# A change to a kernel

A Trainium2 kernel in raw Bass. Each change is traced through the code before it is run; then its result is given, and at the end why.

## The inputs

From the reference program:

~~~python
kernel_name = 'mk_seq_preln_d1_jaxref_r4_aff5db'
_drawn_inputs = setup_inputs
def setup_inputs(seed: int=0):
    np.random.seed(seed)
    _w = jnp.asarray
    def _L0_attn_setup():
        import jax, jax.numpy as jnp
        import numpy as np
        WINDOW = 16
        B, S, E, H = (2, 512, 256, 16)
        HD = E // H
        def _blocked_mask(seq_len: int) -> jnp.ndarray:
            i = jnp.arange(seq_len)[:, None]
            j = jnp.arange(seq_len)[None, :]
            return (j <= i) & (j >= i - WINDOW)
        key = jax.random.key(seed)
        k1, k2, k3, k4, k5, k6 = jax.random.split(key, 6)
        input_embeddings = jax.random.normal(k1, (B, S, E), dtype=jnp.float32)
        token_ids = jax.random.randint(k2, (B, S), 0, 8000, dtype=jnp.int64)
        in_proj_weight = jax.random.normal(k3, (3 * E, E), dtype=jnp.float32) * 0.02
        in_proj_bias = jax.random.normal(k4, (3 * E,), dtype=jnp.float32) * 0.02
        out_proj_weight = jax.random.normal(k5, (E, E), dtype=jnp.float32) * 0.02
        out_proj_bias = jax.random.normal(k6, (E,), dtype=jnp.float32) * 0.02
        return {'input_embeddings': input_embeddings, 'token_ids': token_ids, 'in_proj_weight': in_proj_weight, 'in_proj_bias': in_proj_bias, 'out_proj_weight': out_proj_weight, 'out_proj_bias': out_proj_bias}
    _L0_attn_in = _L0_attn_setup()
    def _L0_ffn_setup():
        import jax, jax.numpy as jnp
        import numpy as np
        D_MODEL = 256
        key = jax.random.key(seed)
        k_x, k_w, k_a1, k_a2 = jax.random.split(key, 4)
        x = jax.random.normal(k_x, (4, 512, D_MODEL), dtype=jnp.float32)
        weight = jax.random.normal(k_w, (D_MODEL, D_MODEL), dtype=jnp.float32) * 0.02
        aux_weight1 = jax.random.normal(k_a1, (D_MODEL, D_MODEL), dtype=jnp.float32) * 0.02
        aux_weight2 = jax.random.normal(k_a2, (D_MODEL, D_MODEL), dtype=jnp.float32) * 0.02
        bias = jnp.zeros((D_MODEL,), dtype=jnp.float32)
        return {'x': x, 'weight': weight, 'aux_weight1': aux_weight1, 'aux_weight2': aux_weight2, 'bias': bias}
    _L0_ffn_in = _L0_ffn_setup()
    _d = {'L0_attn_input_embeddings': _L0_attn_in['input_embeddings'], 'L0_attn_token_ids': _L0_attn_in['token_ids'], 'L0_attn_in_proj_weight': _L0_attn_in['in_proj_weight'], 'L0_attn_in_proj_bias': _L0_attn_in['in_proj_bias'], 'L0_attn_out_proj_weight': _L0_attn_in['out_proj_weight'], 'L0_attn_out_proj_bias': _L0_attn_in['out_proj_bias'], 'L0_ffn_weight': _L0_ffn_in['weight'], 'L0_ffn_aux_weight1': _L0_ffn_in['aux_weight1'], 'L0_ffn_aux_weight2': _L0_ffn_in['aux_weight2'], 'L0_ffn_bias': _L0_ffn_in['bias']}
    _x0 = _d['L0_attn_input_embeddings']
    _d['L0_attn_input_embeddings'] = jax.random.normal(jax.random.fold_in(jax.random.key(seed), 1), (4, 2048, 256), dtype=_x0.dtype)
    del _x0
    return _d
def setup_inputs(seed=0):
    import zlib
    import numpy as np
    out = dict(_drawn_inputs(seed))
    spreads = {'L0_ffn_bias': (0.0, 2.0)}
    factors = {'L0_attn_in_proj_weight': 8.0,
     'L0_attn_in_proj_bias': 8.0,
     'L0_attn_out_proj_weight': 8.0,
     'L0_attn_out_proj_bias': 12.593,
     'L0_ffn_weight': 8.0,
     'L0_ffn_aux_weight1': 8.0,
     'L0_ffn_aux_weight2': 8.0}
    for name, (base, spread) in spreads.items():
        noise = np.random.default_rng([zlib.crc32(name.encode()), seed]).standard_normal(out[name].shape)
        drawn = base * np.exp(spread * noise) if base else spread * noise
        out[name] = jnp.asarray(drawn.astype(out[name].dtype))
    for name, factor in factors.items():
        out[name] = (out[name] * factor).astype(out[name].dtype)
    return out
~~~

## The kernel

This version passes the check below. Parts that the changes do not touch are left out, as marked.

~~~python
from collections import namedtuple
from contextlib import ExitStack
from itertools import count
import concourse.bass as bass
from concourse import mybir
F32 = mybir.dt.float32
BF16 = mybir.dt.bfloat16
F16 = mybir.dt.float16
I32 = mybir.dt.int32
ALU = mybir.AluOpType
ACT = mybir.ActivationFunctionType
AX = mybir.AxisListType
P = 128
BATCH, SEQ, EMB, HEADS = 4, 2048, 256, 16
HD = EMB // HEADS
WINDOW = 16
EPS = 1e-5
CHUNK = 512
CPB = SEQ // CHUNK
NCH = BATCH * CPB
TPC = CHUNK // P
HALVES = EMB // P
KBS = SEQ // P
HG = 4
PAIRS = BATCH * HALVES
# ... lines 26 to 31 left out
FAST_K = (0, 1, 0)
FAST_DOT = len(FAST_Q) * HD
FAST_ROWS = FAST_DOT + 1
HALF_P = P // 2
PASS_HEADS = HEADS // HALVES
QUADS = PASS_HEADS // 2
KEYS = HALF_P
KBLOCKS = SEQ // KEYS
KPC = CHUNK // KEYS
# ... lines 41 to 62 left out
FAST_BAND = KEYS + WINDOW
# ... lines 64 to 71 left out
def bass_preln_layer(nc, x, w_qkv_t, b_qk, b_v, b_v_sides, w_o_t, b_o, w1_t, a1_t, a2, b_f, out):
    q_parts = nc.dram_tensor("q_parts", (PAIRS, 2, P, SEQ), F16, kind="Internal").ap()
    k_parts = nc.dram_tensor("k_parts", (PAIRS, 2, P, SEQ), F16, kind="Internal").ap()
    guard_keys = nc.dram_tensor("guard_keys", (1, HEADS // 2, SEQ), F16, kind="Internal").ap()
    row_inverse = nc.dram_tensor("row_inverse", (HEADS, CHUNK), F32, kind="Internal").ap()
    q_exact = nc.dram_tensor("q_exact", (PAIRS, PARTS, P, SEQ), BF16, kind="Internal").ap()
    k_exact = nc.dram_tensor("k_exact", (PAIRS, PARTS, P, SEQ), BF16, kind="Internal").ap()
    row_guards = nc.dram_tensor("row_guards", (PAIRS, PARTS, HEADS // HALVES, SEQ), BF16, kind="Internal").ap()
    v_ones = nc.dram_tensor("v_ones", (PAIRS, 2, P, KBS, HG * 2 * HD), F32, kind="Internal").ap()
    context = nc.dram_tensor("context", (PAIRS, P, SEQ), F32, kind="Internal").ap()
    with ExitStack() as ctx:
        def sb(name, shape, dt=F32):
            return ctx.enter_context(nc.sbuf_tensor(name, shape, dt))
        def sem(name):
            return ctx.enter_context(nc.semaphore(name))
        keep = {
            "ident": sb("ident", [P, P]),
            "w_qkv": sb("w_qkv", [P, HALVES, 3 * EMB]),
# ... lines 90 to 96 left out
            "half_power": sb("half_power", [HEADS, 1]),
            "eps": sb("eps", [P, TPC]),
            "head_of": sb("head_of", [P, HALVES, 2 * HEADS], BF16),
            "zeros": sb("zeros", [HEADS, CHUNK], F16),
            "worst": sb("worst", [HEADS, 3, BATCH]),
# ... lines 102 to 105 left out
        with ExitStack() as fast:
            def fast_sb(name, shape, dt=F32):
                return fast.enter_context(nc.sbuf_tensor(name, shape, dt))
            lay = {
                "qs": fast_sb("qs", [P, HEADS // 2, CHUNK], F16),
                "ks": fast_sb("ks", [P, HEADS // 2, SEQ], F16),
                "vs": [fast_sb(f"vs{i}", [P, V_SIZE]) for i in range(2)],
                "guard": fast_sb("guard", [HEADS, CHUNK], F16),
                "qs_in": [sem(f"qs_in{hg}") for hg in range(HALVES)],
            }
            first_batch(nc, keep, lay, x, w_qkv_t, b_qk, b_v_sides, q_parts, k_parts, guard_keys)
            stream(nc, keep, lay, x, w_o_t, b_o, b_f, w1_t, a1_t, a2, q_parts, k_parts, row_inverse, out)
        exact(nc, keep, x, b_v, q_exact, k_exact, row_guards, v_ones, context, out)
def load_queries(sp, lay, step, hg, q_parts):
    b, qc = divmod(step, CPB)
    for e in range(2):
        for r in range(len(FAST_Q)):
            rows = slice(e * HALF_P + r * HD, e * HALF_P + (r + 1) * HD)
# ... lines 124 to 132 stand in the diff
                sp.wait_ge(scored, at + n)
            rows = slice(e * HALF_P + r * HD, e * HALF_P + (r + 1) * HD)
            src = k_parts[b * HALVES + hg, FAST_K[r], :, tokens].rearrange("(u e d) t -> e d u t", e=2, d=HD)[e]
            sp.dma_start(lay["ks"][rows, hg * QUADS:(hg + 1) * QUADS, tokens], src).then_inc(lay["qs_in"][hg], 16)
def load_guards(sp, lay, hg, guard):
    for e in range(2):
        row = e * HALF_P + FAST_DOT
        sp.dma_start(lay["qs"][row:row + 1, hg * QUADS:(hg + 1) * QUADS],
                     guard[hg * PASS_HEADS + e:(hg + 1) * PASS_HEADS:2]).then_inc(lay["qs_in"][hg], 16)
def loads_until(step):
    return 16 * (6 * (step + 1) + (6 * CPB + 2) * (step // CPB + 1))
def first_batch(nc, keep, lay, x, w_qkv_t, b_qk, b_v_sides, q_parts, k_parts, guard_keys):
    with ExitStack() as ctx:
        def sb(name, shape, dt=F32):
            return ctx.enter_context(nc.sbuf_tensor(name, shape, dt))
        def bank(name, shape):
            return ctx.enter_context(nc.psum_tensor(name, shape, F32))
        def sem(name):
            return ctx.enter_context(nc.semaphore(name))
        ident, w_qkv, bias_qk, head_of = keep["ident"], keep["w_qkv"], keep["bias_qk"], keep["head_of"]
        vs = lay["vs"][0]
        guard_row = sb("guard_row", [HEADS // 2, SEQ], F16)
        xin = sb("xin", [P, CPB, TPC, EMB])
        stats = sb("stats", [P, TPC, 6])
        mean_var = sb("mean_var", [P, TPC, 2])
# ... lines 158 to 168 stand in the diff
        shift = sb("shift", [HEADS, 1])
        guard = lay["guard"]
        ps_turn = [bank("ps_turn1", [P, CHUNK]), bank("ps_turn0", [P, CHUNK])]
        ps_norm = ps_turn[1]
        ps_qk = bank("ps_qk", [P, 4, CHUNK])
        ps_v = bank("ps_v", [P, KPC, P])
        bias_qk_in = sem("bias_qk_in")
        w_qkv_in = sem("w_qkv_in")
# ... lines 177 to 181 left out
        x_in = [sem(f"x_in{cc}") for cc in range(CPB)]
# ... lines 183 to 186 left out
        xn_done = sem("xn_done")
        turned = sem("turned")
        turn_copied = sem("turn_copied")
        qk_ready = sem("qk_ready")
        qk_copied = sem("qk_copied")
        squared = sem("squared")
# ... lines 193 to 195 left out
        v_ready = sem("v_ready")
        v_copied = sem("v_copied")
        norms_ready = sem("norms_ready")
        norms_copied = sem("norms_copied")
        max_done = sem("max_done")
# ... lines 201 to 204 left out
        guard_done = sem("guard_done")
        parts_out = [sem("parts_out0"), sem("parts_out1")]
        x_tiles = x.rearrange("(c t p) e -> c p t e", t=TPC, p=P)
        block = ctx.enter_context(nc.Block())
        @block.sync
        def _(sp):
            sp.dma_start(xin[:, 0], x_tiles[0]).then_inc(x_in[0], 16)
            sp.dma_start(w_qkv[:], w_qkv_t.rearrange("(h p) n -> p h n", p=P)).then_inc(w_qkv_in, 16)
            sp.dma_start(bias_qk[:], b_qk).then_inc(bias_qk_in, 16)
            for cc in range(1, CPB):
                sp.dma_start(xin[:, cc], x_tiles[cc]).then_inc(x_in[cc], 16)
            for side in range(2):
                sp.dma_start(keep["bias_v"][side * HALF_P:(side + 1) * HALF_P],
                             b_v_sides[side].partition_broadcast(HALF_P)).then_inc(bias_v_in, 16)
            sp.wait_ge(cleared, 1)
            sp.dma_start(guard_keys[0], guard_row[:]).then_inc(guard_row_out, 16)
            sp.wait_ge(guard_row_out, 16)
            for e in range(2):
                row = e * HALF_P + FAST_DOT
# ... lines 224 to 233 stand in the diff
                    dst = (q_parts, k_parts)[j // 2]
                    sp.dma_start(dst[j % 2, :, :, cc * CHUNK:(cc + 1) * CHUNK].rearrange("a p t -> p a t"),
                                 parts[:, cc % 2, j]).then_inc(parts_out[cc % 2], 16)
                if cc:
# ... lines 238 to 247 stand in the diff
            pool.memset(keep["eps"][:], EPS).then_inc(consts, 1)
            pool.memset(ident[:], 0.0).then_inc(consts, 1)
            pool.wait_ge(consts, 3)
            pool.affine_select(out=ident[:], in_=ident[:], compare_op=ALU.not_equal, fill=1.0, base=0,
                               pattern=[[-1, P]], channel_multiplier=1).then_inc(consts, 1)
            def rsqrt(c):
                pool.wait_ge(stats_done, c + 1)
                pool.tensor_tensor(var_eps[:], mean_var[:, :, 1], keep["eps"][:], ALU.add).then_inc(eps_added, 1)
                pool.wait_ge(eps_added, c + 1)
                pool.tensor_tensor(rstd[:], var_eps[:], keep["minus_half"][:], ALU.pow).then_inc(rstd_done, 1)
            def set_ones(buffer, count):
                columns = lay["vs"][buffer][:, 0:KBLOCKS * V_ROW].rearrange("p (n d) -> p n d", d=V_COLS)
                pool.memset(columns[:, :, HD:V_COLS], 1.0).then_inc(cleared, 1)
                pool.memset(lay["vs"][buffer][:, KBLOCKS * V_ROW:], 1.0).then_inc(cleared, 1)
# ... lines 262 to 267 left out
            pool.memset(head_of[:], 1.0).then_inc(consts, 1)
            pool.wait_ge(consts, 5)
            pool.affine_select(out=head_of[:], in_=head_of[:], compare_op=ALU.is_ge, fill=0.0, base=0,
                               pattern=[[P, HALVES], [-HD, 2 * HEADS]], channel_multiplier=1).then_inc(consts, 1)
            pool.wait_ge(consts, 6)
            pool.affine_select(out=head_of[:], in_=head_of[:], compare_op=ALU.is_ge, fill=0.0, base=HD - 1,
                               pattern=[[-P, HALVES], [HD, 2 * HEADS]], channel_multiplier=-1).then_inc(consts, 1)
# ... lines 275 to 284 left out
            for side in range(2):
                half = keep["allowed"][side * HALF_P:(side + 1) * HALF_P]
# ... lines 287 to 292 left out
            pool.wait_ge(max_done, 2)
            pool.tensor_tensor(product[:], qk_max[:, 0:1], qk_max[:, 1:2], ALU.mult).then_inc(product_done, 1)
            pool.wait_ge(product_done, 1)
            pool.tensor_copy(keep["worst"][:, 0:2, 0], qk_max[:]).then_inc(worst_done, 1)
# ... lines 297 to 303 left out
        def _(dve):
            def normalise_a(c):
                dve.wait_ge(x_in[c], 16)
                if c:
                    dve.wait_ge(rstd_done, c)
                for t in range(TPC):
                    dve.bn_stats(stats[:, t], xin[:, c, t]).then_inc(stats_step, 1)
# ... lines 311 to 314 left out
            def normalise_b(c):
# ... lines 316 to 318 left out
                for t in range(TPC):
                    last = dve.tensor_scalar(xn[:, t], xin[:, c, t], mean_var[:, t, 0:1], rstd[:, t:t + 1],
                                             ALU.subtract, ALU.mult)
                last.then_inc(xn_done, 1)
            def split(c, j):
                par = c % 2
                dve.wait_ge(qk_copied, c * 4 + j + 1)
                dve.tensor_scalar(parts[:, par, j, 0], qk_f[:, j], SCALE_UP, None, ALU.mult).then_inc(high_done, 1)
                dve.wait_ge(high_done, c * 4 + j + 1)
                dve.scalar_tensor_tensor(out=parts[:, par, j, 1], in0=qk_f[:, j], scalar=SCALE_UP,
                                         in1=parts[:, par, j, 0], op0=ALU.mult, op1=ALU.subtract).then_inc(low_done, 1)
            def step(c):
                par = c % 2
                dve.wait_ge(parts_out[par], c // 2 * 64)
                more = c < CPB - 1
                if more:
                    normalise_a(c + 1)
# ... lines 336 to 349 stand in the diff
                        vs[:, at:at + 4 * V_ROW].rearrange("p (k n d) -> p k n d", k=4, d=V_COLS)[:, :, :, 0:HD],
                        ps_v[:, k * 4:k * 4 + 4].rearrange("p k (n d) -> p k n d", d=HD),
                        keep["bias_v"][:].rearrange("p (n d) -> p n d", d=HD).unsqueeze(1).to_broadcast(
# ... lines 353 to 373 stand in the diff
            act.activation(bias_qk[:, 0:HALVES], bias_qk[:, 0:HALVES], ACT.Copy, scale=HD ** -0.5).then_inc(q_bias_scaled, 1)
            act.wait_ge(q_bias_scaled, 1)
# ... lines 376 to 382 stand in the diff
                    act.wait_ge(qk_ready, c * 4 + j + 1)
                    if c:
                        act.wait_ge(low_done, c * 4 + j - 3)
                    act.activation(qk_f[:, j], ps_qk[:, j], ACT.Identity, bias=bias_qk[:, j:j + 1],
                                   scale=scale).then_inc(qk_copied, 1)
                    if c:
# ... lines 389 to 399 stand in the diff
                for t in range(TPC):
                    last = pe.transpose(ps_turn[half][:, t * P:(t + 1) * P], xn[:, t, half * P:(half + 1) * P],
                                        ident[:])
                last.then_inc(turned, 1)
            pe.wait_ge(consts, 4)
            pe.wait_ge(xn_done, 1)
            turn(0, 0)
            turn(0, 1)
# ... lines 408 to 455 stand in the diff
    at = kb * KEYS - qc * CHUNK
    lo, hi = max(at, 0), min(at + FAST_BAND, CHUNK)
    return (lo, hi - lo, lo - at) if lo < hi else None
def stream(nc, keep, lay, x, w_o_t, b_o, b_f, w1_t, a1_t, a2, q_parts, k_parts, row_inverse, out):
    with ExitStack() as ctx:
        def sb(name, shape, dt=F32):
            return ctx.enter_context(nc.sbuf_tensor(name, shape, dt))
# ... lines 463 to 466 left out
        ident, w_qkv, bias_qk, head_of = keep["ident"], keep["w_qkv"], keep["bias_qk"], keep["head_of"]
        qs, ks = lay["qs"], lay["ks"]
# ... lines 469 to 476 left out
        xin = sb("s_xin", [P, TPC, EMB])
        xt = sb("s_xt", [P, HALVES, CHUNK])
        qk_f = sb("s_qk_f", [P, 2, CHUNK])
        squares = sb("s_squares", [P, 4, CHUNK], BF16)
# ... lines 481 to 493 left out
        qk_sq = sb("s_qk_sq", [HEADS, 2, CPB])
        qk_max = sb("s_qk_max", [HEADS, 2])
        product = sb("s_product", [HEADS, 1])
        bound = sb("s_bound", [HEADS, 1])
        shift = sb("s_shift", [HEADS, 1])
        guard = lay["guard"]
# ... lines 500 to 502 left out
        over = sb("s_over", [HEADS, 3, BATCH])
        over_any = sb("s_over_any", [HEADS, 1])
# ... lines 505 to 511 left out
        scored = sem("scored")
# ... lines 513 to 524 left out
        x_in = sem("s_x_in")
# ... lines 526 to 528 left out
        xn_done = sem("s_xn_done")
        turned = sem("s_turned")
        turn_copied = sem("s_turn_copied")
        qk_ready = sem("s_qk_ready")
# ... lines 533 to 535 left out
        squared = sem("s_squared")
        v_ready = sem("s_v_ready")
        v_copied = sem("s_v_copied")
        norms_ready = sem("s_norms_ready")
        norms_copied = sem("s_norms_copied")
        max_done = sem("s_max_done")
        worst_done = sem("s_worst_done")
        shift_done = sem("s_shift_done")
        guard_done = sem("s_guard_done")
        ffn_in = sem("ffn_in")
# ... lines 546 to 550 left out
        parts_out = sem("s_parts_out")
# ... lines 552 to 569 left out
        a1t, a2s, w1t, a12 = f_xn[:, 0:2], f_xn[:, 2:4], pre[:, 0:2], pre[:, 2:4]
        x_tiles = x.rearrange("(c t p) e -> c p t e", t=TPC, p=P)
        out_tiles = out.rearrange("(c t p) e -> c p t e", t=TPC, p=P)
        PROJECTED = NCH - CPB
        def unit(u):
            step, r = divmod(u, STEP)
            b, qc = divmod(step, CPB)
            hg, i = divmod(r, KBLOCKS)
# ... lines 578 to 594 left out
        def _(sp):
            def move_sums(step, hg):
# ... lines 597 to 600 left out
                for side in range(2):
                    first = (hg * PASS_HEADS + side * HG) * 8
                    sp.dma_start(sums[first:first + HG * 8], raw[HD:P:32, side]).then_inc(sums_in, 16)
            def move_context(step, hg):
                move_sums(step, hg)
                if step:
                    sp.wait_ge(y_ready, step * 2)
                for side in range(2):
                    for c in range(HG):
                        rows = slice((side * HG + c) * HD, (side * HG + c + 1) * HD)
                        sp.dma_start(ctx_in[rows, hg], raw[32 * c:32 * c + HD, side]).then_inc(ctx_moved, 16)
            def spread_inverse(step, hg):
                n = step * HALVES + hg
                sp.wait_ge(inverted, n + 1)
                heads = row_inverse[hg * PASS_HEADS:(hg + 1) * PASS_HEADS]
                if step:
                    sp.wait_ge(inverse_in, (n - 1) * 16)
                sp.dma_start(heads.rearrange("h (k t) -> (h k) t", t=HALF_P), sums_inv[hg * HALF_P:(hg + 1) * HALF_P]
# ... lines 619 to 622 left out
                sp.dma_start(inverse[:, hg], heads.unsqueeze(1).to_broadcast([PASS_HEADS, HD, CHUNK])
                             ).then_inc(inverse_in, 16)
            def store_part(step, j):
                b, qc = divmod(step + CPB, CPB)
                sp.wait_ge(low_done, step * 4 + j + 1)
                dst = (q_parts, k_parts)[j // 2]
                sp.dma_start(dst[b * HALVES + j % 2, :, :, qc * CHUNK:(qc + 1) * CHUNK].rearrange("a p t -> p a t"),
                             parts[:, j]).then_inc(parts_out, 16)
            def start_chunk(c):
                if c:
                    sp.wait_ge(result_done, c)
                sp.dma_start(x2[:], x_tiles[c]).then_inc(x2_in, 16)
# ... lines 635 to 637 left out
            def run_step(step):
# ... lines 639 to 641 left out
                if step:
                    sp.wait_ge(scored, begun)
                    load_queries(sp, lay, step, 1, q_parts)
# ... lines 645 to 649 left out
                if step + 1 < PROJECTED:
                    sp.wait_ge(turned, step + 1)
                    sp.dma_start(xin[:], x_tiles[CPB + step + 1]).then_inc(x_in, 16)
                if step and qc == 0:
                    load_guards(sp, lay, 1, guard)
                    for cc in range(CPB):
                        load_keys(sp, lay, b, 1, cc, k_parts, scored, begun + 2 * 12 + 6 * cc)
# ... lines 657 to 659 left out
                if step + 1 < NCH and not qc == CPB - 1:
                    sp.wait_ge(scored, begun + STEP)
                    load_queries(sp, lay, step + 1, 0, q_parts)
                move_context(step, 0)
                spread_inverse(step, 0)
                if projects and qc == CPB - 1:
                    for cc in range(CPB - 1):
                        load_keys(sp, lay, b + 1, 0, cc, k_parts, scored, begun + 2 * 37 + 6 * cc)
                if projects:
                    store_part(step, 2)
                    store_part(step, 3)
                if projects and qc == CPB - 1:
                    sp.wait_ge(parts_out, (step + 1) * 64)
                    load_keys(sp, lay, b + 1, 0, CPB - 1, k_parts, scored, begun + 2 * 48)
# ... lines 674 to 687 stand in the diff
            start_chunk(NCH - 1)
            move_sums(NCH - 1, 1)
            spread_inverse(NCH - 1, 1)
            for t in range(TPC):
                sp.wait_ge(result_done, TAIL + t + 1)
                sp.dma_start(out_tiles[NCH - 1][:, t], pre[:, t]).then_inc(stored, 16)
            sp.wait_ge(stored, (NCH - 1) * 16 + TPC * 16)
        @block.gpsimd
        def _(pool):
# ... lines 697 to 707 left out
            def square(step, j):
# ... lines 709 to 711 left out
                pool.tensor_tensor(squares[:, j], qk_f[:, j % 2], qk_f[:, j % 2], ALU.mult).then_inc(squared, 1)
# ... lines 713 to 717 left out
            def guard_of(b):
                pool.wait_ge(max_done, 2 * b + 2)
                pool.tensor_tensor(product[:], qk_max[:, 0:1], qk_max[:, 1:2], ALU.mult).then_inc(pool_step, 1)
                pool.wait_ge(pool_step, next(pool_steps))
                pool.tensor_copy(keep["worst"][:, 0:2, b + 1], qk_max[:]).then_inc(worst_done, 1)
# ... lines 723 to 725 left out
                if b:
                    pool.wait_ge(guard_done, b)
# ... lines 728 to 757 left out
        def _(dve):
            def mask(u):
                _, qc, _, _, kb = unit(u)
# ... lines 761 to 791 left out
            def statistics(step):
                dve.wait_ge(x_in, step * 16 + 16)
                for t in range(TPC):
                    dve.bn_stats(stats[:, t], xin[:, t]).then_inc(stats_step, 1)
# ... lines 796 to 802 left out
            def normalise(step, pair):
# ... lines 804 to 808 left out
                last.then_inc(xn_done, 1)
            def copy_turned(step):
                dve.wait_ge(turned, step + 1)
                if step:
                    dve.wait_ge(v_ready, step * 2)
                for part in range(2):
                    dve.tensor_copy(xt[:].rearrange("p k (t r i) -> p r k t i", r=2, i=HALF_P)[:, part],
                                    spare[part][:].rearrange("p (k t i) -> p k t i", k=HALVES, t=TPC)
                                    ).then_inc(turn_copied, 1)
            def take_qk(step, j):
                n = step * 4 + j
                dve.wait_ge(qk_ready, n + 1)
                if n >= 2:
                    dve.wait_ge(squared, n - 1)
# ... lines 823 to 830 left out
                if step:
                    dve.wait_ge(parts_out, step * 64)
# ... lines 833 to 837 left out
            def take_v(step, half):
                b, qc = divmod(step + CPB, CPB)
                dve.wait_ge(v_ready, step * 2 + half + 1)
                if step >= CPB:
                    dve.wait_ge(summed, (b - 1) * CPB * STEP)
                at = (qc * KPC + half * 4) * V_ROW
                columns = lay["vs"][b % 2][:, at:at + 4 * V_ROW].rearrange(
                    "p (k n d) -> p k n d", k=4, d=V_COLS)[:, :, :, 0:HD]
                dve.tensor_tensor(
                    columns, spare[0][:].rearrange("p (k n d) -> p k n d", k=4, d=HD),
                    keep["bias_v"][:].rearrange("p (n d) -> p n d", d=HD).unsqueeze(1).to_broadcast(
                        [P, 4, HALVES * HG, HD]), ALU.add).then_inc(dve_step, 1)
                dve.wait_ge(dve_step, next(dve_steps))
                dve.tensor_tensor(columns, columns, spare[1][:].rearrange("p (k n d) -> p k n d", k=4, d=HD),
                                  ALU.add).then_inc(v_copied, 1)
            def take_norms(step):
                b, qc = divmod(step, CPB)
                both = qk_f[0:HALF_P, 0]
                dve.wait_ge(norms_ready, step + 1)
                if b and qc == 0:
                    dve.wait_ge(max_done, 2 * b)
                dve.tensor_copy(both, spare[0][0:HALF_P]).then_inc(dve_step, 1)
                dve.wait_ge(dve_step, next(dve_steps))
                dve.tensor_tensor(both, both, spare[1][0:HALF_P], ALU.add).then_inc(dve_step, 1)
                dve.wait_ge(dve_step, next(dve_steps))
                for w in range(2):
                    dve.tensor_reduce(qk_sq[:, w, qc:qc + 1], qk_f[32 * w:32 * w + HEADS, 0], AX.X,
                                      ALU.max).then_inc(norms_copied, 1)
            def take_maxima(b):
                dve.wait_ge(norms_copied, 2 * CPB * (b + 1))
                if b:
                    dve.wait_ge(worst_done, 2 * b)
                for w in range(2):
                    dve.tensor_reduce(qk_max[:, w:w + 1], qk_sq[:, w], AX.X, ALU.max).then_inc(max_done, 1)
            def write_guard(b):
                dve.wait_ge(shift_done, b + 1)
                for hg in range(HALVES):
                    dve.wait_ge(lay["qs_in"][hg], loads_until(b * CPB))
                dve.tensor_scalar(guard[:], keep["zeros"][:], shift[:], None, ALU.add).then_inc(guard_done, 1)
# ... lines 877 to 1003 left out
            dve.tensor_reduce(fine[:], sums_fine[:], AX.X, ALU.min).then_inc(fine_ready, 1)
# ... lines 1005 to 1010 left out
            dve.tensor_reduce(over_any[:], over[:], AX.XY, ALU.max).then_inc(over_step, 1)
            dve.wait_ge(fine_ready, 2)
            dve.wait_ge(over_step, 3)
            dve.tensor_tensor(bad[0:HEADS], bad[0:HEADS], over_any[:], ALU.max).then_inc(fine_ready, 1)
# ... lines 1015 to 1059 left out
        def _(act):
# ... lines 1061 to 1063 left out
            for u in range(NCH * STEP):
                step, r = divmod(u, STEP)
                for slot in range(2):
                    act.wait_ge(scored, 2 * u + slot + 1)
# ... lines 1068 to 1099 left out
        def _(pe):
            def score(u, slot):
                _, qc, hg, i, kb = unit(u)
                if slot == 0 and i == 0:
                    pe.wait_ge(lay["qs_in"][hg], loads_until(u // STEP))
# ... lines 1105 to 1115 left out
                last.then_inc(scored, 1)
            def weigh(u):
                b, qc, hg, i, kb = unit(u)
                if i == 0:
                    if u:
                        pe.wait_ge(out_free, u // KBLOCKS)
                    if b and qc == 0 and hg == 0:
                        pe.wait_ge(v_copied, b * CPB * 2)
# ... lines 1124 to 1134 left out
            def fold_ffn(stage):
                if stage == 0:
                    pe.wait_ge(ffn_in, 3 * 16)
# ... lines 1138 to 1164 left out
            def turn(step, i):
                if i == 0:
                    pe.wait_ge(xn_done, step * 2 + 2)
                    if step == 1:
                        pe.wait_ge(v_copied, 2)
                    if step > 1:
                        pe.wait_ge(pre_done, step * 2 - 2)
                last = turned_tiles(xin, i // 2, i % 2)
                if i == 3:
                    last.then_inc(turned, 1)
            def project_qk(step, j, i):
                n, k = divmod(i, HALVES)
                if i == 0:
                    if j == 0:
                        pe.wait_ge(turn_copied, step * 2 + 2)
                    elif j == 2 and step:
                        pe.wait_ge(x2_done, step * 2)
                    elif j == 2:
                        pe.wait_ge(ffn_copied, 1)
                    else:
                        pe.wait_ge(qk_copied, step * 4 + j)
                last = product(n * EMB, lambda rows, c: w_qkv[rows, k, j * P + 32 * c:j * P + 32 * c + 32],
                               xt[:, k, n * EMB:(n + 1) * EMB], k)
                if i == 3:
                    last.then_inc(qk_ready, 1)
            def project_v(step, half, i):
                if i == 0:
                    if half == 0:
                        pe.wait_ge(qk_copied, step * 4 + 4)
                    else:
                        pe.wait_ge(norms_copied, step * 2 + 2)
                kb = half * 4 + i
                for k in range(HALVES):
                    for c in range(4):
                        side, part_keys = divmod(c, 2)
                        keys = slice(kb * KEYS + part_keys * 32, kb * KEYS + part_keys * 32 + 32)
                        for part in range(2):
                            rows = slice(part * HALF_P, part * HALF_P + HALF_P)
                            last = pe.matmul(spare[part][32 * c:32 * c + 32, i * P:(i + 1) * P], xt[rows, k, keys],
                                             w_qkv[rows, k, 2 * EMB + side * P:2 * EMB + (side + 1) * P],
                                             start=(k == 0), stop=(k == HALVES - 1))
                if i == 3:
                    last.then_inc(v_ready, 1)
            def sum_squares(step):
                pe.wait_ge(squared, step * 4 + 4)
                pe.wait_ge(v_copied, step * 2 + 1)
                for k in range(HALVES):
                    for w in range(2):
                        for part in range(2):
                            rows = slice(part * HALF_P, part * HALF_P + HALF_P)
                            last = pe.matmul(spare[part][32 * w:32 * w + 32], head_of[rows, k], squares[rows, 2 * w + k],
                                             start=(k == 0), stop=(k == HALVES - 1))
                last.then_inc(norms_ready, 1)
# ... lines 1218 to 1335 left out
def exact_project(nc, sems, passed, banks, keep, x, b_v, q_exact, k_exact, v_ones):
    with ExitStack() as ctx:
        def sb(name, shape, dt=F32):
            return ctx.enter_context(nc.sbuf_tensor(name, shape, dt))
        def sem(name):
            return sems.enter_context(nc.semaphore(name))
        ident, w_qkv, bias_qk = keep["ident"], keep["w_qkv"], keep["bias_qk"]
        bias_v = sb("e_bias_v", [P, EMB])
        xin = sb("e_xin", [P, TPC, EMB])
# ... lines 1345 to 1349 left out
        xt = sb("e_xt", [P, HALVES, CHUNK])
# ... lines 1351 to 1354 left out
        ps_turn, ps_qk = banks[:, 0:2], banks[:, 2:6]
        ps_v = banks[:, 6:8].rearrange("p a (t e) -> p (a t) e", e=EMB)
        bias_in = sem("e_bias_in")
        x_in = sem("e_x_in")
# ... lines 1359 to 1363 left out
        xn_done = sem("e_xn_done")
        turned = sem("e_turned")
        turn_copied = sem("e_turn_copied")
        qk_ready = sem("e_qk_ready")
        qk_copied = sem("e_qk_copied")
        v_ready = sem("e_v_ready")
        v_copied = sem("e_v_copied")
# ... lines 1371 to 1375 left out
        x_tiles = x.rearrange("(c t p) e -> c p t e", t=TPC, p=P)
        def project_sync(sp):
            sp.sem_inc(stored, BEGUN)
            sp.dma_start(bias_v[:], b_v.partition_broadcast(P)).then_inc(bias_in, 16)
            with sp.Fori(0, BATCH) as b:
                for cc in range(CPB):
# ... lines 1382 to 1385 left out
                    for j in range(4):
                        sp.wait_ge(split_done, c * 4 + j + 1)
                        carry(sp, passed)
                        dst = (q_exact, k_exact)[j // 2]
# ... lines 1390 to 1473 left out
def exact_attend(nc, sems, passed, banks, keep, q_exact, k_exact, row_guards, v_ones, context):
    with ExitStack() as ctx:
        def sb(name, shape, dt=F32):
            return ctx.enter_context(nc.sbuf_tensor(name, shape, dt))
# ... lines 1478 to 1505 left out
        scored = sem("g_scored")
# ... lines 1507 to 1534 left out
        def attend_sync(sp):
            def body(n, par, g):
# ... lines 1537 to 1549 left out
                dst = row_guards[bass.ds(n, 1), :, par * HG:(par + 1) * HG].rearrange(
# ... lines 1551 to 1567 left out
        def attend_tensor(pe):
            def body(n, par, g):
# ... lines 1570 to 1585 left out
                for u in range(UNITS):
                    qc, kb = divmod(u, KBS)
# ... lines 1588 to 1653 left out
def exact_finish(nc, sems, passed, banks, keep, x, context, out):
    with ExitStack() as ctx:
        def sb(name, shape, dt=F32):
            return ctx.enter_context(nc.sbuf_tensor(name, shape, dt))
# ... lines 1658 to 1661 left out
        xin = sb("f_xin", [P, CPB, TPC, EMB])
# ... lines 1663 to 1668 left out
        xt = sb("f_xt", [P, HALVES, CHUNK])
# ... lines 1670 to 1673 left out
        ps_turn = banks[:, 4:6]
# ... lines 1675 to 1683 left out
        xn_done = sem("f_xn_done")
        turned = sem("f_turned")
        turn_copied = sem("f_turn_copied")
# ... lines 1687 to 1691 left out
        x_tiles = x.rearrange("(c t p) e -> c p t e", t=TPC, p=P)
# ... lines 1693 to 1711 left out
            def step(c, b, cc):
                nxt = ahead(b, cc, CPB)
                if nxt:
                    sp.wait_ge(y_ready, c * TPC + TPC)
                    carry(sp, passed)
                    sp.wait_ge(biased, c + 1)
                    carry(sp, passed)
                    load(*nxt)
                sp.wait_ge(result_done, c + 1)
                carry(sp, passed)
                sp.dma_start(out_tiles[bass.ds(c, 1)].rearrange("o p t e -> (o p) t e"),
                             result[:, cc % 2]).then_inc(stored[cc % 2], 16)
# ... lines 1724 to 1738 left out
            def step(c, b, cc):
                if ahead(b, cc, 3):
                    pool.wait_ge(result_done, c)
                    add_bias(*ahead(b, cc, 3))
                if ahead(b, cc, 2):
                    rsqrt(*ahead(b, cc, 2))
# ... lines 1745 to 1772 left out
            def step(c, b, cc):
                if ahead(b, cc, 1):
                    normalise(*ahead(b, cc, 1))
                if ahead(b, cc, 2):
                    add_attention(*ahead(b, cc, 2))
                dve.wait_ge(squash_done, c)
                for t in range(TPC):
                    dve.wait_ge(f_ready, c * TPC + 2 * (t // 2) + 2)
                    dve.tensor_tensor(pre[:, t], ps_f[:, t], keep["bias_f"][:], ALU.add).then_inc(pre_done, 1)
                dve.wait_ge(squash_done, c + 1)
                dve.wait_ge(stored[cc % 2], b * 32 + cc // 2 * 16)
                dve.tensor_tensor(result[:, cc % 2], x2[:, cc], squashed[:], ALU.add).then_inc(result_done, 1)
# ... lines 1785 to 1789 left out
            def step(c, b, cc):
                for half in range(HALVES):
                    act.wait_ge(turned, c * 2 + half + 1)
                    act.wait_ge(f_ready, c * TPC)
                    act.activation(xt[:, half], ps_turn[:, half], ACT.Copy).then_inc(turn_copied, 1)
                act.wait_ge(pre_done, c * TPC + TPC)
                act.wait_ge(result_done, c)
                act.activation(squashed[:], pre[:], ACT.Tanh).then_inc(squash_done, 1)
# ... lines 1798 to 1808 left out
            def step(c, b, cc):
                pe.wait_ge(xn_done, c + 1)
                pe.wait_ge(turn_copied, c * 2)
                carry(pe, passed)
                for half in range(HALVES):
                    for t in range(TPC):
                        last = pe.transpose(ps_turn[:, half, t * P:(t + 1) * P], xn[:, t, half * P:(half + 1) * P],
                                            ident[:])
                    last.then_inc(turned, 1)
                if ahead(b, cc, 2):
                    project_out(*ahead(b, cc, 2))
                pe.wait_ge(turn_copied, c * 2 + 2)
                pe.wait_ge(pre_done, c * TPC)
                for t in range(TPC):
                    for k in range(HALVES):
                        last = pe.matmul(ps_f[:, t], xt[:, k, t * P:(t + 1) * P], keep["w_ffn"][:, k],
                                         start=(k == 0), stop=(k == HALVES - 1))
                    last.then_inc(f_ready, 1)
# ... lines 1827 to 1830 left out
def exact(nc, keep, x, b_v, q_exact, k_exact, row_guards, v_ones, context, out):
    with ExitStack() as ctx:
        met = ctx.enter_context(nc.semaphore("met"))
        passed = ctx.enter_context(nc.semaphore("passed"))
        banks = ctx.enter_context(nc.psum_tensor("e_banks", [P, 8, CHUNK], F32))
# ... lines 1836 to 1920 left out
~~~

## The check

Each version is built for the chip and then run in the instruction-level simulator with its race detector on. The run must end, and the outputs must be finite and agree with the reference within bounds. A version can fail by a data race, a semaphore race, a deadlock, NaN or inf, wrong values, a read of memory that it has not written, or a refusal by the build. The simulator fills memory that was never written with NaN and refuses most reads of bytes that still belong to an earlier tile.

## Change 1, to the kernel above

~~~diff
--- before.py
+++ after.py
@@ -124,9 +124,9 @@
             src = q_parts[b * HALVES + hg, FAST_Q[r], :, qc * CHUNK:(qc + 1) * CHUNK].rearrange(
                 "(u e d) t -> e d u t", e=2, d=HD)[e]
             sp.dma_start(lay["qs"][rows, hg * QUADS:(hg + 1) * QUADS], src).then_inc(lay["qs_in"][hg], 16)
-def load_keys(sp, lay, b, hg, cc, k_parts, scored=None, at=0):
+def load_keys(sp, lay, b, hg, cc, k_parts, scored=None, at=0, parities=(0, 1)):
     tokens = slice(cc * CHUNK, (cc + 1) * CHUNK)
-    for e in range(2):
+    for e in parities:
         for r in range(len(FAST_K)):
             n = e * len(FAST_K) + r
             if scored is not None and n % 2 == 0:
@@ -158,11 +158,11 @@
         var_eps = sb("var_eps", [P, TPC])
         rstd = sb("rstd", [P, TPC])
         xn = sb("xn", [P, TPC, EMB])
-        xt = sb("xt", [P, 2, HALVES, CHUNK])
+        xt = sb("xt", [P, CPB, HALVES, CHUNK])
         qk_f = sb("qk_f", [P, 4, CHUNK])
         squares = sb("squares", [P, 4, CHUNK], BF16)
         parts = sb("parts", [P, 2, 4, 2, CHUNK], F16)
-        qk_sq = sb("qk_sq", [HEADS, 2, CPB])
+        qk_sq = sb("qk_sq", [HALF_P, CPB])
         qk_max = sb("qk_max", [HEADS, 2])
         product = sb("product", [HEADS, 1])
         bound = sb("bound", [HEADS, 1])
@@ -224,10 +224,10 @@
                 sp.dma_start(lay["ks"][row:row + 1], guard_keys).then_inc(guard_keys_in, 16)
             def load_chunk(cc):
                 sp.wait_ge(parts_out[cc % 2], (cc // 2 + 1) * 64)
-                for hg in range(HALVES):
-                    if cc == 0:
+                if cc == 0:
+                    for hg in range(HALVES):
                         load_queries(sp, lay, 0, hg, q_parts)
-                    load_keys(sp, lay, 0, hg, cc, k_parts)
+                load_keys(sp, lay, 0, 0, cc, k_parts)
             for cc in range(CPB):
                 for j in range(4):
                     sp.wait_ge(low_done, cc * 4 + j + 1)
@@ -238,10 +238,8 @@
                     load_chunk(cc - 1)
             for par in range(2):
                 sp.wait_ge(parts_out[par], CPB // 2 * 64)
-            load_keys(sp, lay, 0, 0, CPB - 1, k_parts)
+            load_keys(sp, lay, 0, 0, CPB - 1, k_parts, parities=(0,))
             sp.wait_ge(guard_keys_in, 2 * 16)
-            sp.wait_ge(guard_done, 1)
-            load_guards(sp, lay, 0, guard)
         @block.gpsimd
         def _(pool):
             pool.memset(keep["minus_half"][:], -0.5).then_inc(consts, 1)
@@ -336,14 +334,16 @@
                 split(c, 0)
                 if more:
                     normalise_b(c + 1)
-                for j in range(1, 4):
+                split(c, 1)
+                if c:
+                    take_norms(c - 1)
+                for j in range(2, 4):
                     split(c, j)
+            def take_v(c):
                 if c == 0:
                     dve.wait_ge(cleared, 3)
                     dve.wait_ge(bias_v_in, 2 * 16)
                 for k in range(KPC // 4):
-                    if k:
-                        take_norms(c)
                     dve.wait_ge(v_ready, c * 2 + k + 1)
                     at = (c * KPC + k * 4) * V_ROW
                     dve.tensor_tensor(
@@ -353,21 +353,24 @@
                             [P, 4, HALVES * HG, HD]), ALU.add).then_inc(v_copied, 1)
             def take_norms(c):
                 dve.wait_ge(norms_ready, c + 1)
-                for w in range(2):
-                    dve.tensor_reduce(qk_sq[:, w, c:c + 1], ps_norm[32 * w:32 * w + HEADS], AX.X,
-                                      ALU.max).then_inc(norms_copied, 1)
+                dve.tensor_reduce(qk_sq[:, c:c + 1], ps_norm[0:HALF_P], AX.X, ALU.max).then_inc(norms_copied, 1)
                 if c == CPB - 1:
-                    dve.wait_ge(norms_copied, 2 * CPB)
+                    dve.wait_ge(norms_copied, CPB)
                     for w in range(2):
-                        dve.tensor_reduce(qk_max[:, w:w + 1], qk_sq[:, w], AX.X, ALU.max).then_inc(max_done, 1)
+                        dve.tensor_reduce(qk_max[:, w:w + 1], qk_sq[32 * w:32 * w + HEADS], AX.X, ALU.max
+                                          ).then_inc(max_done, 1)
             normalise_a(0)
             dve.wait_ge(consts, 2)
             normalise_b(0)
             for c in range(CPB):
                 step(c)
+            take_norms(CPB - 1)
+            take_v(0)
             dve.wait_ge(cleared, 7)
             dve.wait_ge(shift_done, 1)
             dve.tensor_scalar(guard[:], keep["zeros"][:], shift[:], None, ALU.add).then_inc(guard_done, 1)
+            for c in range(1, CPB):
+                take_v(c)
         @block.scalar
         def _(act):
             act.wait_ge(bias_qk_in, 16)
@@ -376,7 +379,7 @@
             def copy_turned(c):
                 for half in range(HALVES):
                     act.wait_ge(turned, c * 2 + half + 1)
-                    act.activation(xt[:, c % 2, half], ps_turn[half][:], ACT.Identity).then_inc(turn_copied, 1)
+                    act.activation(xt[:, c, half], ps_turn[half][:], ACT.Identity).then_inc(turn_copied, 1)
             def step(c):
                 for j in range(4):
                     scale = HD ** -0.5 if j < HALVES else 1.0
@@ -389,11 +392,16 @@
                         act.wait_ge(norms_ready, c)
                     act.activation(squares[:, j], ps_qk[:, j], ACT.Square, bias=bias_qk[:, j:j + 1],
                                    scale=scale).then_inc(squared, 1)
-                if c < CPB - 1:
-                    copy_turned(c + 1)
+                    if j == 2 and c < CPB - 1:
+                        copy_turned(c + 1)
             copy_turned(0)
             for c in range(CPB):
                 step(c)
+            for par in range(2):
+                act.wait_ge(parts_out[par], CPB // 2 * 64)
+            load_keys(act, lay, 0, 0, CPB - 1, k_parts, parities=(1,))
+            act.wait_ge(guard_done, 1)
+            load_guards(act, lay, 0, guard)
         @block.tensor
         def _(pe):
             def turn(c, half):
@@ -408,48 +416,52 @@
             pe.wait_ge(w_qkv_in, 16)
             def sum_squares(c):
                 pe.wait_ge(squared, c * 4 + 4)
-                if c < CPB - 1:
-                    pe.wait_ge(turn_copied, c * 2 + 4)
+                pe.wait_ge(turn_copied, min(c * 2 + 4, CPB * 2))
                 if c == 0:
                     pe.wait_ge(consts, 7)
                 for j in range(4):
                     at = 32 * (j // 2)
-                    last = pe.matmul(ps_norm[at:at + HEADS], head_of[:, j % 2, 0:HEADS], squares[:, j],
+                    last = pe.matmul(ps_norm[at:at + 2 * HEADS], head_of[:, j % 2], squares[:, j],
                                      start=(j % 2 == 0), stop=(j % 2 == 1))
                 last.then_inc(norms_ready, 1)
-            def step(c):
-                par = c % 2
-                more = c < CPB - 1
-                pe.wait_ge(turn_copied, c * 2 + 2)
-                for j in range(4):
-                    if c:
-                        pe.wait_ge(squared, c * 4 + j - 3)
-                    for k in range(HALVES):
-                        last = pe.matmul(ps_qk[:, j], w_qkv[:, k, j * P:(j + 1) * P], xt[:, par, k],
-                                         start=(k == 0), stop=(k == HALVES - 1))
-                    last.then_inc(qk_ready, 1)
-                if more:
-                    pe.wait_ge(xn_done, c + 2)
-                    turn(c + 1, 0)
+            def project_qk(c, j):
                 if c:
-                    pe.wait_ge(norms_copied, c * 2)
-                if more:
-                    turn(c + 1, 1)
-                for kb in range(KPC):
-                    if kb == KPC // 2:
-                        sum_squares(c)
+                    pe.wait_ge(squared, c * 4 + j - 3)
+                for k in range(HALVES):
+                    last = pe.matmul(ps_qk[:, j], w_qkv[:, k, j * P:(j + 1) * P], xt[:, c, k],
+                                     start=(k == 0), stop=(k == HALVES - 1))
+                last.then_inc(qk_ready, 1)
+            def project_v(c, half):
+                for kb in range(half * 4, half * 4 + 4):
                     if c and kb % 4 == 0:
-                        pe.wait_ge(v_copied, c * 2 - 1 + kb // 4)
+                        pe.wait_ge(v_copied, c * 2 - 1 + half)
                     for k in range(HALVES):
                         for side in range(2):
                             last = pe.matmul(ps_v[side * HALF_P:(side + 1) * HALF_P, kb],
-                                             xt[:, par, k, kb * KEYS:(kb + 1) * KEYS],
+                                             xt[:, c, k, kb * KEYS:(kb + 1) * KEYS],
                                              w_qkv[:, k, 2 * EMB + side * P:2 * EMB + (side + 1) * P],
                                              start=(k == 0), stop=(k == HALVES - 1))
-                    if kb % 4 == 3:
-                        last.then_inc(v_ready, 1)
+                last.then_inc(v_ready, 1)
             for c in range(CPB):
-                step(c)
+                pe.wait_ge(turn_copied, c * 2 + 2)
+                project_qk(c, 0)
+                project_qk(c, 1)
+                if c:
+                    sum_squares(c - 1)
+                project_qk(c, 2)
+                if c < CPB - 1:
+                    pe.wait_ge(xn_done, c + 2)
+                    turn(c + 1, 0)
+                    if c:
+                        pe.wait_ge(norms_copied, c)
+                    turn(c + 1, 1)
+                project_qk(c, 3)
+            project_v(0, 0)
+            sum_squares(CPB - 1)
+            project_v(0, 1)
+            for c in range(1, CPB):
+                for half in range(2):
+                    project_v(c, half)
 def key_order(qc):
     return [(KPC * qc + 2 * KPC + i) % KBLOCKS for i in range(KBLOCKS)]
 def masked_columns(qc, kb):
@@ -674,14 +686,15 @@
                     load_queries(sp, lay, step + 1, 0, q_parts)
                     sp.wait_ge(guard_done, b + 1)
                     load_guards(sp, lay, 0, guard)
-            load_keys(sp, lay, 0, 1, CPB - 1, k_parts)
+            sp.dma_start(xin[:], x_tiles[CPB]).then_inc(x_in, 16)
             load_guards(sp, lay, 1, guard)
-            sp.dma_start(xin[:], x_tiles[CPB]).then_inc(x_in, 16)
+            for cc in range(CPB):
+                load_keys(sp, lay, 0, 1, cc, k_parts, scored, 2 * (2 + 3 * cc))
+            for dst, src in ((a1t, a1_t), (a2s, a2), (w1t, w1_t)):
+                sp.dma_start(dst, src.rearrange("(h p) n -> p h n", p=P)).then_inc(ffn_in, 16)
             sp.dma_start(keep["w_o"][:], w_o_t.rearrange("(h p) n -> p h n", p=P)).then_inc(rest_in, 16)
             for dst, src in ((keep["bias_o"], b_o), (keep["bias_f"], b_f)):
                 sp.dma_start(dst[:], src.partition_broadcast(P)).then_inc(rest_in, 16)
-            for dst, src in ((a1t, a1_t), (a2s, a2), (w1t, w1_t)):
-                sp.dma_start(dst, src.rearrange("(h p) n -> p h n", p=P)).then_inc(ffn_in, 16)
             for step in range(NCH):
                 run_step(step)
             store_result(NCH - 2)
~~~

### Trace

1. The hunks in order:
 - `load_keys` gains `parities`.
 - `xt` goes from 2 to CPB=4 slots; `qk_sq` becomes [64, 4].
 - `load_chunk` loads keys for hg 0 only. SP's last key load is e=0 only, and its wait on `guard_done` and its `load_guards` go.
 - DVE: `take_norms(c-1)` runs after `split(c, 1)`, and `take_v` moves behind all the steps.
 - `take_norms` is one reduce over ps_norm[0:64]; `norms_copied` counts 1 per chunk, formerly 2.
 - ACT: `xt[:, c, half]`, `copy_turned` after j=2, and at its end key loads e=1 and guards.
 - PE: `sum_squares` writes 32 rows per w; `step` is split into `project_qk` and `project_v` in a new order.
 - `stream`: the hg 1 key loads for batch 0 come with `scored` waits, and the ffn loads move forward.

2. Are the wider norm matmuls sound? `head_of` is [P, 2, 32]. The first select keeps p + 128h - 16n >= 0, so columns n=16..31 become zero, since p + 128h is at most 255. Rows 16..31 and 48..63 therefore receive zeros, and ps_norm[0:64] is fully written. Each w sits in its own 32-partition quadrant, so each `start` clears only its own bits. The reduce of qk_sq[32:48] into qk_max rows 0..15 reads start partition 32 with one input, and waits `norms_copied` 4, the new total. Values and shapes agree.

3. Can the steady loop deadlock? At c=0: PE waits `turn_copied` 2, runs qk 0, 1, 2, then waits `xn_done` 2. DVE's `normalise_b(1)` follows `split(0, 0)`, which needs only `qk_copied` 1. Turns 2 and 3 follow, then qk 3; ACT does `copy_turned(1)` between j=2 and j=3.
 At c=1: ACT's first square waits `norms_ready` 1, from `sum_squares(0)`, which PE issues after qk(1,0) and qk(1,1). Those wait `squared` 1 and 2. `sum_squares(0)` waits `squared` 4 and `turn_copied` min(4,8)=4, all from step 0. PE's `turn(2, 1)` waits `norms_copied` 1, from DVE after `split(1, 1)`, which needs ACT j=1 only. No cycle.
 c=2 is alike with counts 8, 6 and 2.

4. Who guards the bank of `ps_norm`, which is `ps_turn[1]`? Its accesses in order are turn(c,1) write, ACT copy, `sum_squares` write, DVE reduce, next turn write. turn(1,1) after turn(0,1): closed by `turn_copied` 2 at the loop head. `sum_squares(0)` after the copy of turn(1,1): `turn_copied` 4. turn(2,1) after the reduce of chunk 0: `norms_copied` 1. turn(3,1) after the reduce of chunk 1: `norms_copied` 2.

5. The last round differs. At c=3 PE runs `sum_squares(2)`, then qk(3,2). The block `if c < CPB - 1:` is skipped, and with it `pe.wait_ge(norms_copied, c)`. The removed `step` had `if c: pe.wait_ge(norms_copied, c * 2)` outside `if more`, so it did wait at c=3. Afterwards come qk(3,3), `project_v(0, 0)` and `sum_squares(3)`, which writes ps_norm[0:64] again. DVE reads `sum_squares(2)`'s result in `take_norms(2)`, inside step(3) after `split(3, 1)`. Does anything order that read before the write?

6. `sum_squares(3)` waits `squared` 16 and `turn_copied` 8. `turn_copied` 8 comes from ACT in its step 2. `squared` 16 is ACT's square (3,3). ACT's waits in step 3 are `qk_ready` 13..16, `low_done` 4c+j-3 = 9..12, and `norms_ready` 3. `low_done` 12 is `split(2, 3)`, the end of DVE step 2; nothing names DVE step 3. `project_v(0, 0)` has no `v_copied` wait since c=0, and qk(3, j) waits only `squared` 9..12. PE's latest `norms_copied` wait is 2, at c=2, which `take_norms(1)` meets; `take_norms(2)` supplies 3 and nobody on PE waits for it. The ACT and PE lines of step 3 are all printed, so no hidden wait is left on this path. The question stays open: the read and the write are unordered.

7. What could happen: DVE may be delayed in step 3 by `parts_out` 64 and two splits of two passes each, while ACT and PE proceed to `sum_squares(3)`. By the Trainium skill's PSUM text, different engines touching one bank and quadrant at once collide with no arbitration, and the bank must be guarded by semaphore. Even without an overlap in time, no chain of increments proves the order, and `take_norms(2)`'s own wait `norms_ready` 3 would also accept 4.

8. `take_v` and `ps_v`: 8 x 128 fp32 is two banks, one per half. `project_v(c, half)` waits `v_copied` 2c-1+half, which is exactly the previous chunk's copy of that half; c=1 waits 1 and 2. DVE's `take_v(0)` follows `take_norms(3)`; PE issues project_v(0,0), `sum_squares(3)`, project_v(0,1) without needing `v_copied`. No stall. Every `xt[:, c]` has its own slot, so late V reads are safe.

9. Loads: hg 0 gets 6 queries, 18 + 3 + 3 keys and 2 guards, 32 in all; `loads_until(0)` is 16*(6+26) = 512. ACT waits both `parts_out` at 128 before its key DMAs and `guard_done` 1 before its guard DMAs. In `stream`, hg 1 key waits reach 4+18+4 = 26, while hg 0 scoring yields 64 without hg 1. SP's reading of `guard` in `load_guards(…, 1, guard)` now rests on the block's end after ACT's `guard_done` wait; that boundary's synchronization is not printed. The `xt` growth is 8 KiB per partition; the total cannot be formed, since `V_SIZE` and other buffers are left out.

10. The step 6 finding is structural and holds on every schedule: a PE write and a DVE read of ps_norm[0:64] with no ordering wait, because the last `norms_copied` wait vanished with the `if`. Deadlock was excluded in step 3 and wrong shapes in step 2. The forecast is a data race on the `ps_norm` bank between `take_norms(2)` and `sum_squares(3)`.

Verdict before the run: it fails with a data race (chance of passing: 7 in 100).

### Result

The version failed with a data race.

~~~text
PsumBankConflict: PSUM bank conflict (core 0): PE WRITE(ps_turn0) and the earlier DVE READ(ps_turn0) both use PSUM bank 1, partitions 0-31, and nothing orders them: the earlier instruction is DVE instruction #79 and engine PE is only synchronized with DVE instructions through #74.
Prior Instruction I-345 : DVE TensorReduce wait:S[norms_ready]>=3 out=[dt.float32@qk_sq_set+2:[[4, 64], [1, 1]]] in=[dt.float32@ps_turn0_set:[[512, 64], [1, 512]]] op=AluOpType.max axis=AxisListType.X  update:S[norms_copied]++1
Current Instruction I-608 :  PE Matmult wait:S[turn_copied]>=8 out=[dt.float32@ps_turn0_set:[[512, 32], [1, 512]]] in=[dt.bfloat16@squares_set:[[2048, 128], [1, 512]], dt.bfloat16@head_of_set:[[64, 128], [1, 32]]] start_tensor_calc=True stop_tensor_calc=False tile_size=(128, 32) tile_position=(0, 0) 
~~~

## Trying a fix

Steps 5 and 6 found it: DVE #79, waiting `norms_ready` 3, is `take_norms(2)`; I-608, waiting `turn_copied` 8, opens `sum_squares(3)`. Bank `ps_turn0` is `ps_norm`. PE must wait `norms_copied` 3 before that call; earlier rounds already wait before `turn(c + 1, 1)`.

~~~diff
--- before.py
+++ after.py
@@ -458,4 +458,5 @@
                 project_qk(c, 3)
             project_v(0, 0)
+            pe.wait_ge(norms_copied, CPB - 1)
             sum_squares(CPB - 1)
             project_v(0, 1)
~~~

Count 3 is supplied by `take_norms(2)`, so the write follows the read. That reduce follows `split(3, 1)`, which needs only `qk_copied` 14, so no cycle arises. The fourth increment needs `norms_ready` 4 and so follows the new wait. The bank counts of `ps_v` and the 512 of the loads agree. A fault at the boundary into `stream` or in the SBUF total, behind left-out lines, is the remaining risk. Chance of passing: 88 in 100.

The patched version passed the check.

The pass confirms the wait before `sum_squares(CPB - 1)`; the patched version was not run on a chip. It cures the fault with needed order only. PE gives up running that call ahead of `take_norms(2)`, while `project_v(0, 0)` stays free. The forecast's "needs only `qk_copied` 14" is false: `dve.wait_ge(parts_out[par], c // 2 * 64)` also asks 64, from chunk 1's stores, so still no cycle.

## Why change 1 failed

Within one PSUM bank and quadrant, a write must come after the last read by another engine of what stood there, proved by a chain of waits. The Trainium skill's PSUM page says that overlapping engines on one bank and quadrant raise an error and corrupt reads, so on a chip the maxima could be wrong. In the passing kernel `pe.wait_ge(norms_copied, c * 2)` stood outside `if more` and waited for 6 at the last chunk.

The trace in hindsight. The forecast before the run was right, by the true cause. Steps 5 and 6 decided it, and they hold: the wait dropped by the `if`, then the chain from `squared` 16 to `low_done` 12, which ends at DVE step 2. The result settles the question in step 6.

The doubt in step 9 about the end of the block before `load_guards(sp, lay, 1, guard)` rests on a synchronization that is not printed; the patched version keeps that line unchanged and passed. The trace named no second fault, and none showed. Step 3 leaves waits out where it says that `split(0, 0)` needs only `qk_copied` 1 and `split(1, 1)` ACT j=1 only: DVE's `normalise_a` before each also waits for `x_in` and `rstd_done`, which loads and Pool supply.

To carry over. When a reordering moves a PSUM reuse wait under a condition that skips the last trip, check each later access to that bank and quadrant against the last one by another engine, following the remaining semaphores to the exact instruction they reach on that engine.
